# A change to a kernel

A Trainium2 kernel in raw Bass. Each change is traced through the code before it is run; then its result is given, and at the end why.

## The inputs

The reference program's inputs, by name, type and shape:

~~~text
L0_attn_x: float32 [16, 512, 128]
L0_attn_Wq: float32 [128, 128]
L0_attn_Wk: float32 [128, 128]
L0_attn_Wv: float32 [128, 128]
L0_ffn_gate_w: float32 [128, 8]
L0_ffn_gate_b: float32 [8]
L0_ffn_w1: float32 [8, 128, 512]
L0_ffn_b1: float32 [8, 512]
L0_ffn_w2: float32 [8, 512, 128]
L0_ffn_b2: float32 [8, 128]
L1_attn_W_qkv: float32 [384, 128]
L1_ffn_router_W: float32 [128, 8]
L1_ffn_router_b: float32 [8]
L1_ffn_W1: float32 [8, 128, 512]
L1_ffn_b1: float32 [8, 512]
L1_ffn_W2: float32 [8, 512, 128]
L1_ffn_b2: float32 [8, 128]
~~~

## The kernel

This version passes the check below. Parts that the changes do not touch are left out, as marked.

~~~python
from contextlib import ExitStack
import concourse.bass as bass
from concourse import mybir
P = 128
ALU = mybir.AluOpType
ACT = mybir.ActivationFunctionType
AX = mybir.AxisListType
F32 = mybir.dt.float32
F16 = mybir.dt.float16
I32 = mybir.dt.int32
U32 = mybir.dt.uint32
RSQRT_SEED = 0x5F3759DF
NEWTON = 3
def past(engine, sem, value):
    if not (isinstance(value, int) and value <= 0):
        engine.wait_ge(sem, value)
def in_pairs(engine, n, body, peeled=1):
    for b in range(2 * peeled):
        body(b, b // 2, b % 2)
    with engine.Fori(peeled, n // 2 - 1) as j:
# ... lines 21 to 24 left out
def within(b, n):
    return not isinstance(b, int) or 0 <= b < n
def build(nc, x_d, wq_d, wk_d, wv_d, gate_w, gate_b, ew1, eb1, ew2, eb2, wqkv_d, router_w, router_b,
          fw1, fb1, fw2, fb2, out_d):
    NB, TB, D = x_d.shape
    E, _, FF = ew1.shape
    NH = 16
    DH = D // NH
    K = TB // P
    NT = NB * K
    NU = NB // 2
    NJ = NU // 2
    KU = 2 * K
    KH = K // 2
    C = FF // P
# ... lines 40 to 46 stand in the diff
    MTP = MT + 1
    LN_EPS, L2_EPS, K_EPS = 1e-5, 1e-12, 1e-6
    QK_SCALE = float(D) ** -0.5
    KV_SCALE = float(DH) ** -0.5
# ... lines 51 to 63 stand in the diff
        w2_16 = sb("w2_16", [P, E, 2, C, D], F16)
        b1_rows = sb("b1_rows", [2 * E * C, P], F32)
        b1 = sb("b1", [P, 2, E, C], F32)
        b2_rows = sb("b2_rows", [2 * E, D], F32)
        b2_16 = sb("b2_16", [2 * E, 2, D], F16)
        b2 = sb("b2", [2, 2, E, D], F16)
        w_in = sb("w_in", [P, 2, 2, FF], F32)
# ... lines 71 to 78 left out
        xg = sb("xg", [P, RING, 2, RW], F32)
        wsmall = xg[:, :, :, :].rearrange("p s t n -> p (s t n)")[:, 0:6 * D].rearrange(
            "p (i n) -> p i n", i=6)
        m16 = sb("m16", [P, 2, D], F16)
        wv16 = sb("wv16", [P, 2, D], F16)
        wqkv16 = sb("wqkv16", [P, 2, 3 * D], F16)
# ... lines 85 to 91 stand in the diff
        nw_y = sb("nw_y", [P, 2 * KU], F32)
        nw_a = sb("nw_a", [P, 2 * KU], F32)
        shift = sb("shift", [P, 2 * KU], F32)
        lg = sb("lg", [P, NT, E], F32)
        best = sb("best", [P, NT], F32)
        expert = sb("expert", [P, NT], F32)
        second = sb("second", [P, NT // 2], F32)
        gate = sb("gate", [P, NT], F32)
        onehot = sb("onehot", [P, NT, E], F16)
        small = sb("small", [P, 8, E], F32)
        smalli = sb("smalli", [P, 2, E], I32)
        tile_expert = sb("tile_expert", [P, MTP], I32)
        pos = sb("pos", [P, NT], U32)
        token = sb("token", [P, NT], U32)
        tv = sb("tv", [P, 4 * 2 * TB // 2], F32)
        t16 = tv[:, 0:2 * TB].bitcast(F16).rearrange("p (b h n) -> p b h n", b=2, h=2)
        xnf = tv[:, :].rearrange("p (b k d) -> p b k d", b=2, k=KU)
        v16 = tv[:, 2 * TB:4 * TB].bitcast(F16).rearrange("p (b h k n) -> p b h k n", b=2, h=2, k=K)
        prob = sb("prob", [P, 2, TB], F32)
        pt16 = sb("pt16", [P, 2, 2, K, P], F16)
        nmax = sb("nmax", [P, K], F32)
        rsum = sb("rsum", [P, K], F32)
# ... lines 114 to 120 stand in the diff
        ks = sb("ks", [P, 1], F32)
        ss = sb("ss", [P, 2, 3, KH * 2 * NH], F32)
        half30 = sb("half30", [P, 1], F32)
        rdn = sb("rdn", [P, K, NH], F32)
        xgt = sb("xgt", [P, 2, 2, TS], F16)
        h32 = pt16[:, :, :, :, :].rearrange("p a b k n -> p (a b k n)").bitcast(F32).rearrange(
# ... lines 127 to 140 stand in the diff
        s_small = sem("s_small")
        s_b2 = sem("s_b2")
        s_x = [sem(f"s_x{p}") for p in range(2)]
# ... lines 144 to 157 stand in the diff
                ["under_top", "gate_e", "gate"]]
        L = [{n: sem(f"{n}_{l}") for n in NAMES + ONLY[l]} for l in range(2)]
        LIN = {n: sem(f"lin_{n}") for n in ["qkv", "sq_v", "step", "rstep", "rdn", "r0", "qn", "exp", "sp", "kv", "qt", "kvs",
                                            "qts", "out", "att"]}
        def xnt(b):
# ... lines 163 to 177 stand in the diff
            src = t[bass.ds(2 * u, 2)] if not isinstance(u, int) else t[2 * u:2 * u + 2]
            return src.rearrange("o (k p) d -> p (o k) d", p=P)
        def weights_high(engine, copy, l, e, j, p):
            def of(t):
                return t[:, bass.ds(e, 1)] if not isinstance(e, int) else t[:, e:e + 1]
            S = L[l]
            engine.wait_ge(S[f"w1_in{p}"], 16 * (j + 1))
            copy(of(w1_16)[:, :, 0, :], w_in[:, p, 0:1, :]).then_inc(S["w1_hi"], 1)
            engine.wait_ge(S[f"w2_in{p}"], 16 * (j + 1))
            copy(of(w2_16).rearrange("p o h c d -> p o h (c d)")[:, :, 0, :], w_in[:, p, 1:2, :]).then_inc(S["w2_hi"], 1)
        def experts_of(engine, first, n):
            src = (tile_expert[0:1, first:first + n] if isinstance(first, int)
                   else tile_expert[0:1, bass.ds(first, n)])
            _, values = nc.values_load_multi_w_load_instructions(
                src, engines=[engine.engine], min_val=0, max_val=E - 1,
                skip_runtime_bounds_check_because="the routing clamps them to the number of experts")
            return [bass.ds(value, 1) for value in values]
        block = ctx.enter_context(nc.Block())
        @block.sync
# ... lines 197 to 203 stand in the diff
                S = L[l]
                past(sp_, S["w1_lo"], e - 1)
                sp_.dma_start(w_in[:, p, 0, :], of(w1).rearrange("o d f -> d (o f)")).then_inc(S[f"w1_in{p}"], 16)
                past(sp_, S["w2_lo"], e - 1)
# ... lines 208 to 218 stand in the diff
                sp_.dma_start(wsmall[:, i, :], w).then_inc(s_small, 16)
            sp_.dma_start(wsmall[:, 3:6, :], wqkv_d.rearrange("(g o) d -> o g d", g=3)).then_inc(s_small, 16)
            for l, (w, b) in enumerate(((gate_w, gate_b), (router_w, router_b))):
                sp_.dma_start(rw32[:, l, :], w).then_inc(s_small, 16)
                sp_.dma_start(rbias[:, l, :], b.rearrange("(o e) -> o e", o=1).to_broadcast([P, E])).then_inc(s_small, 16)
            for l, b in enumerate((eb1, fb1)):
                sp_.dma_start(b1_rows[l * E * C:(l + 1) * E * C, :], b.rearrange("e (c p) -> (e c) p", p=P)).then_inc(
                    s_small, 16)
            for l, b in enumerate((eb2, fb2)):
                sp_.dma_start(b2_rows[l * E:l * E + E, :], b).then_inc(s_b2, 16)
            weights = (ew1, ew2)
            for u in range(2):
                load_x(0, 2 + u, 1, u)
            for e in range(2):
                load_expert(0, e, 0, e, *weights)
            with sp_.Fori(1, NJ - 1) as j:
                for p in range(2):
                    load_x(0, 2 * j + 2 + p, j + 1, p)
                for p in range(2):
                    load_expert(0, 2 * j + p, j, p, *weights)
            for p in range(2):
                load_expert(0, E - 2 + p, NJ - 1, p, *weights)
# ... lines 241 to 248 stand in the diff
            sp_.dma_start(b2[:, :, :, :], b2_d).then_inc(s_b2_in, 16)
            def experts(l):
                def rows(t, s):
                    part = t[bass.ds(s * TS, TS)] if not isinstance(s, int) else t[s * TS:s * TS + TS]
                    return part.rearrange("(t p) n -> p t n", p=P)
                def step(s, j, r):
                    past(sp_, L[l][f"st{r}"], 32 * j)
                    src = rows_d[l][bass.ds(s * TS, TS)] if not isinstance(s, int) else rows_d[l][s * TS:s * TS + TS]
                    sp_.dma_start(xg[:, r, :, :], src.rearrange("(t p) n -> p t n", p=P)).then_inc(
                        L[l][f"ld{r}"], 16)
                for i in range(8):
                    sp_.wait_ge(L[l][f"scat{i}"], 16 * NT // 8)
                for s in range(RING):
                    step(s, 0, s)
                with sp_.Fori(1, MT // RING) as j:
                    for r in range(RING):
                        step(RING * j + r, j, r)
                for s in range(MT // RING * RING, MT):
                    step(s, s // RING, s % RING)
                for r in range(RING):
                    sp_.wait_ge(L[l][f"st{r}"], 32 * len(range(r, MT, RING)))
            experts(0)
            weights = (fw1, fw2)
            for j in range(2):
                for p in range(2):
                    load_x(1, 2 * j + p, j, p)
            for e in range(2):
                load_expert(1, e, 0, e, *weights)
            with sp_.Fori(1, NJ - 1) as j:
                for p in range(2):
                    load_x(1, 2 * j + 2 + p, j + 1, p)
                for p in range(2):
                    load_expert(1, 2 * j + p, j, p, *weights)
            for p in range(2):
                load_expert(1, E - 2 + p, NJ - 1, p, *weights)
            experts(1)
# ... lines 285 to 299 stand in the diff
                   allow_small_or_imprecise_dtypes=True).then_inc(s_const, 1)
            g.iota(token[:].bitcast(I32), [[P, NT]], base=0, channel_multiplier=1).then_inc(s_const, 1)
            pool.wait_ge(s_const, 11)
            g.affine_select(out=ident32[:], in_=ident32[:], compare_op=ALU.not_equal, fill=1.0, base=0,
                            pattern=[[-1, P]], channel_multiplier=1).then_inc(s_const, 1)
            g.affine_select(out=before16[:], in_=ones16[:], compare_op=ALU.is_gt, fill=0.0, base=0,
                            pattern=[[1, P]], channel_multiplier=-1).then_inc(s_const, 1)
            hm = headmask[:, :].rearrange("p (h d) -> p h d", h=NH)
            g.affine_select(out=hm, in_=hm, compare_op=ALU.is_ge, fill=0.0, base=0,
                            pattern=[[-DH, NH], [0, DH]], channel_multiplier=1).then_inc(s_const, 1)
            g.affine_select(out=headcol[:], in_=headcol[:], compare_op=ALU.is_ge, fill=0.0, base=0,
                            pattern=[[-DH, NH]], channel_multiplier=1).then_inc(s_const, 1)
            pool.wait_ge(s_const, 15)
            g.affine_select(out=hm, in_=hm, compare_op=ALU.is_ge, fill=0.0, base=DH - 1,
                            pattern=[[DH, NH], [0, DH]], channel_multiplier=-1).then_inc(s_const, 1)
# ... lines 315 to 321 stand in the diff
                S = L[l]
                w1o = of(w1_16)
                w2o = of(w2_16).rearrange("p o h c d -> p o h (c d)")
                pool.wait_ge(S["w1_hi"], e + 1)
                g.tensor_tensor(w1o[:, :, 1, :], w_in[:, p, 0:1, :], w1o[:, :, 0, :], ALU.subtract).then_inc(
                    S["w1_lo"], 1)
                pool.wait_ge(S["w2_hi"], e + 1)
                g.tensor_tensor(w2o[:, :, 1, :], w_in[:, p, 1:2, :], w2o[:, :, 0, :], ALU.subtract).then_inc(
                    S["w2_lo"], 1)
            def norm_stage(l):
                S = L[l]
                def body(j):
                    if within(j - 1, NJ):
                        weights_low(l, 2 * j - 1, 1)
                    for p in range(2):
# ... lines 337 to 339 left out
                        g.tensor_tensor(hl[:, :, 1, :], xnf[:, p, :, :], hl[:, :, 0, :], ALU.subtract).then_inc(
                            S["lo"], 1)
                    weights_low(l, 2 * j, 0)
                for j in range(NJ):
                    body(j)
                weights_low(l, E - 1, 1)
            def scatter(l):
                pool.wait_ge(L[l]["routed"], 3)
                pool.wait_ge(s_zeroed[l], 16)
                pool.wait_ge(s_const, 19)
                pool.wait_ge(L[l]["hi"], NU)
                pool.wait_ge(L[l]["lo"], NU)
                if l == 1:
                    pool.wait_ge(L[1]["gate"], 1)
                for t in range(NT):
                    if l == 0:
                        pool.wait_ge(L[0]["att"], t + 1)
                    else:
                        pool.wait_ge(LIN["att"], t // K + 1)
                    past(pool, L[l][f"scat{t % 8}"], 16 * (t // 8))
                    g.indirect_dma_start(rows_d[l][:, :], bass.IndirectOffsetOnAxis(pos[:, t:t + 1], 0),
# ... lines 361 to 375 stand in the diff
                experts(l)
        @block.scalar
        def _(act):
            a = nc.scalar
            def norm_stage(l):
                S = L[l]
# ... lines 382 to 388 stand in the diff
                                     bias=shift[:, n:n + 1]).then_inc(S["xn"], 1)
                def to_sbuf(u, p):
                    act.wait_ge(S["xt"], u + 1)
                    for i, b in enumerate((2 * u, 2 * u + 1)):
# ... lines 393 to 395 left out
                def body(j):
# ... lines 397 to 399 left out
                    if within(j - 1, NJ):
                        for p in range(2):
                            to_sbuf(2 * j - 2 + p, p)
                    if l == 1 and j < NJ - 1:
# ... lines 404 to 407 left out
                for j in range(NJ):
# ... lines 409 to 411 left out
                if l == 1:
                    experts_high(NJ - 1)
# ... lines 414 to 417 left out
            def attention():
# ... lines 419 to 431 left out
                def result(b, u, q):
                    act.wait_ge(S["rcp"], u + 1)
                    act.wait_ge(S["pv"], u + 1)
                    a.activation(att(b)[:, q, :], bank[:, 6, 0:D], ACT.Copy,
                                 scale=rden[:, q:q + 1]).then_inc(S["att"], 1)
# ... lines 437 to 439 left out
                def body(b, j, p):
                    for q in range(K):
                        u = K * b + q
                        if within(u - 2, NT):
                            result(b if q >= 2 else b - 1, u - 2, (q + 2) % K)
                        if within(u + 1, NT):
                            softmax_exp(u + 1, (q + 1) % K)
                        if q == 0 and within(b + 1, NB):
# ... lines 448 to 453 left out
                        if q == 2 and within(b + 1, NB):
                            v_high(b + 1, 1 - p)
                in_pairs(act, NB, body)
                result(NB - 1, NT - 2, 2)
                result(NB - 1, NT - 1, 3)
            def linear_attention():
# ... lines 460 to 469 left out
                def inv_norm(b, i):
# ... lines 471 to 473 left out
                    a.activation(r, ss[:, i, 0, :], ACT.Ln, scale=2.0 ** 30).then_inc(S["r0"], 1)
                    act.wait_ge(S["r0"], 3 * h + 1)
                    a.activation(r, r, ACT.Exp, scale=-0.5, bias=half30[:, 0:1]).then_inc(S["r0"], 1)
                    act.wait_ge(S["r0"], 3 * h + 2)
                    a.activation(ss[:, i, 2, :], r, ACT.Square).then_inc(S["r0"], 1)
                def softplus(b, i, p):
# ... lines 480 to 484 left out
                    a.activation(sp[:, p, KH * i:KH * i + KH, :], x, ACT.Ln, bias=1.0).then_inc(S["sp"], 1)
# ... lines 486 to 489 left out
                def body(b, j, p):
                    for i in range(2):
                        if within(b, NB):
                            inv_norm(b, i)
                        if i == 0 and within(b, NB):
                            front(b, 1, p)
                        if i == 1 and within(b + 1, NB):
                            front(b + 1, 0, 1 - p)
                        if i == 0 and within(b - 1, NB):
                            softplus(b - 1, 1, 1 - p)
                        if i == 1 and within(b, NB):
                            softplus(b, 0, p)
                        if i == 1 and within(b - 1, NB):
                            q_out(b - 1)
                front(0, 0, 0)
                in_pairs(act, NB, body)
                body(NB, 0, 0)
            def experts(l):
                S = L[l]
                def hidden(u, r, e):
                    for g in range(2):
                        act.wait_ge(S["up"], 2 * u + g + 1)
                        past(act, S["h_lo"], 2 * u - 1 + g)
                        for c in range(2):
                            n = 2 * g + c
                            a.activation(h32[:, g, c * TS:c * TS + TS],
                                         bank[:, 2 + 2 * (r % 2) + g, c * TS:c * TS + TS],
                                         ACT.Gelu if l == 0 else ACT.Relu,
                                         bias=b1[:, l, e, n:n + 1].rearrange("p o c -> p (o c)")).then_inc(S["h"], 1)
                        if g in HIGH_ON_ACT[l]:
                            past(act, S["down"], u - 1)
                            act.wait_ge(S["h"], 4 * u + 2 * g + 2)
                            a.activation(h16[:, r % 2, 0, 2 * g:2 * g + 2, :].rearrange("p c n -> p (c n)"),
                                         h32[:, g, :], ACT.Copy).then_inc(S["h_hi"], 1)
                def of_sum(u, r):
                    act.wait_ge(S["down"], u + 1)
                    past(act, S["y_v"], u - 1)
                    y = bank[:, 6 + r % 2, 0:2 * D].rearrange("p (t d) -> p t d", t=2)
                    if l == 0:
                        a.activation(act_y[:, r % 2, :, :], y, ACT.Tanh).then_inc(S["act_y"], 1)
# ... lines 530 to 536 stand in the diff
                e = experts_of(act, 0, TURN)
                for u in range(TURN):
                    hidden(u, u, e[u])
                    if u:
                        of_sum(u - 1, u - 1)
                with act.Fori(1, MT // TURN) as j:
# ... lines 543 to 559 left out
        def _(dve):
            v = nc.vector
            count = [0]
            def link(ins):
                count[0] += 1
                ins.then_inc(s_step, 1)
# ... lines 566 to 569 left out
            def small_weights():
# ... lines 571 to 575 left out
                link(v.tensor_scalar(wsmall[:, 0, :], bank[:, 4, 0:D], QK_SCALE, None, ALU.mult))
# ... lines 577 to 584 left out
                dve.wait_ge(s_prep_mm, 4)
                v.tensor_copy(b1[:, :, :, :].rearrange("p l e c -> p (l e c)"), bank[:, 7, 0:2 * E * C]).then_inc(s_prep, 1)
            def norm_stage(l):
                S = L[l]
                def statistics(j):
# ... lines 590 to 596 stand in the diff
                    dve.wait_ge(S["rstd"], NJ)
# ... lines 598 to 604 stand in the diff
                    if u < NU - 1:
                        dve.wait_ge(S["xn"], KU * (u + 1))
                    v.tensor_copy(unit_hl(u)[:, :, 0, :], xnf[:, p, :, :]).then_inc(S["hi"], 1)
                def body(j):
                    n = [0]
                    def step(ins, wait=True):
                        n[0] += 1
                        ins.then_inc(S["norm_step"], 1)
                        if wait:
                            dve.wait_ge(S["norm_step"], NORM_STEPS * j + n[0])
                    dve.wait_ge(S["stats"], 2 * KU * (j + 1))
                    for p in range(2):
                        for k in range(KU):
                            step(v.bn_aggr(mv[:, p, k, :], stats[:, p, k, :]), wait=p and k == KU - 1)
                    m = mv[:, :, :, :].rearrange("p a k t -> p (a k) t")
                    vv, y, w = nw_v[:], nw_y[:], nw_a[:]
                    past(dve, S["xn"], 2 * KU * j)
                    step(v.tensor_scalar(vv, m[:, :, 1], LN_EPS, None, ALU.add))
                    step(v.tensor_scalar(y.bitcast(I32), vv.bitcast(I32), -0.5, float(RSQRT_SEED), ALU.mult, ALU.add))
                    for _ in range(NEWTON):
                        step(v.tensor_tensor(w, y, y, ALU.mult))
                        step(v.scalar_tensor_tensor(out=w, in0=w, scalar=-0.5, in1=vv, op0=ALU.mult, op1=ALU.mult))
                        step(v.scalar_tensor_tensor(out=y, in0=w, scalar=1.5, in1=y, op0=ALU.add, op1=ALU.mult))
                    v.scalar_tensor_tensor(out=shift[:], in0=m[:, :, 0], scalar=-1.0, in1=y,
                                           op0=ALU.mult, op1=ALU.mult).then_inc(S["rstd"], 1)
# ... lines 630 to 632 left out
                    if within(j - 2, NJ):
                        for p in range(2):
                            keep_logits(2 * j - 4 + p, p)
                    if within(j + 1, NJ):
                        statistics(j + 1)
                    if j == NJ - 1:
# ... lines 639 to 645 left out
                def keep_logits(u, p):
                    dve.wait_ge(S["logits"], u + 1)
                    v.tensor_tensor(unit(lg, u), bank[:, 4 + p, 0:KU * E].rearrange("p (k e) -> p k e", k=KU),
                                    rbias[:, l, :].unsqueeze(1).to_broadcast([P, KU, E]), ALU.add).then_inc(S["lg"], 1)
                statistics(0)
                for j in range(NJ):
                    body(j)
                choose(l, 0)
                for u in range(NU - 4, NU):
# ... lines 655 to 660 stand in the diff
                values, one = lg[:, of, :], onehot[:, of, :]
                top_value, chosen = best[:, of], expert[:, of]
                mask = scratch[l][:, 0:NT // 2 * E].rearrange("p (t e) -> p t e", e=E)
                from_last_of_all = from_last[:].unsqueeze(1).to_broadcast(wide)
                def spread(t):
                    return t.unsqueeze(2).to_broadcast(wide)
                def top(out):
                    link(v.tensor_reduce(top_value, values, AX.X, ALU.max))
                    link(v.tensor_tensor(mask, values, spread(top_value), ALU.is_equal))
                    link(v.tensor_tensor(mask, mask, from_last_of_all, ALU.mult))
                    link(v.tensor_reduce(out, mask, AX.X, ALU.max))
                top(chosen)
                if l == 0:
                    link(v.tensor_tensor(mask, from_last_of_all, spread(chosen), ALU.is_equal))
                    link(v.scalar_tensor_tensor(out=values, in0=mask, scalar=-3.0e38, in1=values, op0=ALU.mult,
                                                op1=ALU.add))
# ... lines 677 to 681 left out
            def routing(l):
                S = L[l]
                tot, incl, rank = (scratch[l][:, n * NT * E:(n + 1) * NT * E] for n in range(3))
                cmp = scratch[l][:, 3 * NT * E:3 * NT * E + MTP * E].rearrange("p (t e) -> p t e", e=E)
# ... lines 686 to 692 left out
                def expert_starts():
                    dve.wait_ge(S["routed"], 2)
                    link(v.tensor_tensor_scan(incl, tot, tot, 0.0, ALU.add, ALU.max))
                    ends = inc_v[:, :, NT - 1]
# ... lines 697 to 699 left out
                    link(v.tensor_scalar(smalli[:, 0, :], n, float(TS - 1), None, ALU.add))
                    link(v.tensor_scalar(smalli[:, 1, :], smalli[:, 0, :], TS.bit_length() - 1, None,
                                         ALU.arith_shift_right))
                def expert_tiles():
                    link(v.tensor_copy(nt, smalli[:, 1, :]))
                    link(v.tensor_tensor_scan(tc, nt, nt, 0.0, ALU.add, ALU.max))
                    link(v.tensor_tensor(delta, tc, nt, ALU.subtract))
                    link(v.scalar_tensor_tensor(out=delta, in0=delta, scalar=float(TS), in1=start, op0=ALU.mult,
                                                op1=ALU.subtract))
                    link(v.tensor_tensor(incl, incl, tot, ALU.subtract))
                def token_slots():
                    link(v.tensor_tensor(inc_v, inc_v, delta.unsqueeze(2).to_broadcast([P, E, NT]), ALU.add))
                    te = incl.rearrange("p (e t) -> p t e", e=E)
                    tt = tot.rearrange("p (t e) -> p t e", e=E)
                    link(v.tensor_tensor(tt, te, rank.rearrange("p (t e) -> p t e", e=E), ALU.add))
                    link(v.tensor_tensor(tt, tt, onehot[:], ALU.mult))
                    with nc.allow_low_precision(reason="whole numbers below 2^24, summed in float32"):
                        v.tensor_reduce(pos[:], tt, AX.X, ALU.add).then_inc(S["routed"], 1)
                def tile_experts():
                    link(v.tensor_tensor(cmp, tile_no[:].unsqueeze(2).to_broadcast([P, MTP, E]),
                                         tc.unsqueeze(1).to_broadcast([P, MTP, E]), ALU.is_ge))
                    link(v.tensor_reduce(rank[:, 0:MTP], cmp, AX.X, ALU.add))
                    v.tensor_scalar(tile_expert[:], rank[:, 0:MTP], float(E - 1), None, ALU.min).then_inc(
                        S["routed"], 1)
# ... lines 724 to 730 stand in the diff
                def t_low(b, p):
                    dve.wait_ge(S["t_hi"], b + 1)
                    v.tensor_tensor(t16[:, p, 1, :], bank[:, 7, :], t16[:, p, 0, :], ALU.subtract).then_inc(S["t_lo"], 1)
                def v_low(b, p):
# ... lines 735 to 737 left out
                def row_max(u, q):
                    dve.wait_ge(S["score"], u + 1)
                    past(dve, S["expd"], u - 3)
                    v.tensor_reduce(nmax[:, q:q + 1], bank[:, q, :], AX.X, ALU.max, negate=True).then_inc(S["rmax"], 1)
# ... lines 742 to 748 left out
                def body(b, j, p):
                    for q in range(K):
                        u = K * b + q
                        if within(u + 2, NT):
                            row_max(u + 2, (q + 2) % K)
                        if q == 0 and within(b + 1, NB):
# ... lines 755 to 757 left out
                        v.reciprocal(rden[:, q:q + 1], rsum[:, q:q + 1]).then_inc(S["rcp"], 1)
# ... lines 759 to 762 left out
                        if q == 2 and within(b + 1, NB):
                            v_low(b + 1, 1 - p)
                        if isinstance(b, int) and b == 0:
                            stages[q]()
                in_pairs(dve, NB, body)
            def linear_attention():
                S = LIN
                st = S["step"]
                def front(b, i):
# ... lines 772 to 774 left out
                    v.tensor_reduce(norm2.rearrange("p (k h) -> p k h", k=KH),
                                    sq[:, i, :, :].rearrange("p k (h d) -> p k h d", d=DH), AX.X, ALU.add
                                    ).then_inc(st, 1)
                    dve.wait_ge(st, 4 * h + 1)
                    v.tensor_scalar(norm2, norm2, L2_EPS * L2_EPS, None, ALU.max).then_inc(st, 1)
                def normalise(b, i, p):
# ... lines 781 to 783 left out
                    v.scalar_tensor_tensor(out=w, in0=w, scalar=-0.5, in1=norm2, op0=ALU.mult,
                                           op1=ALU.mult).then_inc(st, 1)
                    dve.wait_ge(st, 4 * h + 3)
                    v.scalar_tensor_tensor(out=r, in0=w, scalar=1.5, in1=r, op0=ALU.add, op1=ALU.mult).then_inc(st, 1)
                    dve.wait_ge(st, 4 * h + 4)
                    dve.wait_ge(S["sq_v"], 2 * h + 2)
                    both = slice(KH * i, KH * i + KH)
                    v.tensor_tensor(qk_n[:, p, both, :].rearrange("p k (h d) -> p k h d", d=DH),
                                    bank[:, both, 0:2 * D].rearrange("p k (h d) -> p k h d", d=DH),
                                    r.rearrange("p (k h) -> p k h", k=KH).unsqueeze(3).to_broadcast(
                                        [P, KH, 2 * NH, DH]), ALU.mult).then_inc(S["qn"], 1)
                def state(b):
                    dve.wait_ge(S["kv"], b + 1)
                    rs = S["rstep"]
                    v.tensor_scalar(ks[:], bank[:, 4, D:D + 1], K_EPS, None, ALU.add).then_inc(rs, 1)
                    v.tensor_tensor(kvs[:, 0:D], bank[:, 4, 0:D], headmask[:], ALU.mult).then_inc(rs, 1)
                    dve.wait_ge(rs, 2 * b + 2)
                    v.tensor_scalar(kvs[:, D:D + NH], headcol[:], ks[:, 0:1], None, ALU.mult).then_inc(S["kvs"], 1)
                def result(b):
# ... lines 803 to 805 left out
                    v.reciprocal(rdn[:, :, :].rearrange("p (a k) h -> p a k h", a=2), o[:, :, :, D:D + NH]).then_inc(rd, 1)
                    dve.wait_ge(rd, b + 1)
                    dst = att(b)
                    for i in range(2):
                        both = slice(2 * i, 2 * i + 2)
                        ins = v.tensor_tensor(dst[:, both, :].rearrange("p k (h d) -> p k h d", d=DH),
                                              o[:, i, :, 0:D].rearrange("p k (h d) -> p k h d", d=DH),
                                              rdn[:, both, :].unsqueeze(3).to_broadcast([P, 2, NH, DH]), ALU.mult)
                    ins.then_inc(S["att"], 1)
                def body(b, j, p):
                    for i in range(2):
                        if within(b - 2, NB):
                            (state, result)[i](b - 2)
                        if within(b, NB):
                            normalise(b, i, p)
                        if i == 0 and within(b, NB):
                            front(b, 1)
                        if i == 1 and within(b + 1, NB):
                            front(b + 1, 0)
                        if isinstance(b, int) and b == 0:
# ... lines 826 to 831 left out
                in_pairs(dve, NB, body)
                body(NB, 0, 0)
                body(NB + 1, 0, 1)
            def experts(l):
                S = L[l]
                def turned(s, r):
                    dve.wait_ge(S["xg_t"], s + 1)
                    past(dve, S["up"], 2 * s - 2)
                    v.tensor_copy(xgt[:, r % 2, :, :],
                                  bank[:, r % 2, 0:TS].bitcast(F16).rearrange("p (h n) -> p h n", h=2)
                                  ).then_inc(S["xg_s"], 1)
                def hidden(u, r):
                    past(dve, S["down"], u - 1)
                    for g in range(2):
                        hi, lo = (h16[:, r % 2, n, 2 * g:2 * g + 2, :].rearrange("p c n -> p (c n)") for n in range(2))
                        if g in HIGH_ON_ACT[l]:
                            dve.wait_ge(S["h_hi"], len(HIGH_ON_ACT[l]) * u + g + 1)
                        else:
                            dve.wait_ge(S["h"], 4 * u + 2 * g + 2)
                            v.tensor_copy(hi, h32[:, g, :]).then_inc(S["h_hi_v"], 1)
# ... lines 852 to 870 stand in the diff
                    if within(s - 1, MT):
                        hidden(s - 1, r - 1)
                    if within(s - 2, MT):
                        of_sum(s - 2, j, r - 2)
                if l == 0:
                    for zeroed in s_zeroed:
                        dve.wait_ge(zeroed, 16)
                for s in range(TURN):
                    step(s, 0, s)
                with dve.Fori(1, MT // TURN) as j:
                    for r in range(TURN):
                        step(TURN * j + r, j, r)
                last = MT // TURN * TURN
                for s in range(last, MT + 2):
# ... lines 885 to 892 left out
        def _(pe):
# ... lines 894 to 899 left out
            pe.wait_ge(s_const, 18)
# ... lines 901 to 904 left out
            pe.transpose(bank[:, 7, 0:2 * E * C], b1_rows[:], ident32[0:2 * E * C, 0:2 * E * C]).then_inc(s_prep_mm, 1)
            def norm_stage(l):
# ... lines 907 to 927 left out
                def body(j):
                    if within(j - 1, NJ):
# ... lines 930 to 935 left out
                for j in range(NJ):
# ... lines 937 to 944 left out
            def attention():
# ... lines 946 to 984 left out
                def body(b, j, p):
                    for q in range(K):
                        u = K * b + q
                        if q == 0 and within(b + 1, NB):
                            t_of(b + 1)
                        if within(u + 2, NT):
# ... lines 991 to 995 left out
                        if q == 2 and within(b + 1, NB):
                            v_of(b + 1)
                        if within(u - 1, NT):
                            weigh(u - 1, (q + 3) % K, p if q else 1 - p)
                in_pairs(pe, NB, body)
                weigh(NT - 1, K - 1, 1)
            def linear_attention():
# ... lines 1003 to 1010 left out
                def state(b, p):
                    pe.wait_ge(S["sp"], 2 * b + 2)
                    past(pe, S["kvs"], b)
                    for k in range(K):
                        m = pe.matmul(bank[:, 4, 0:D + 2], sp[:, p, k, D:2 * D], v_one[:, p, k, :],
# ... lines 1016 to 1018 left out
                    for k in range(K):
                        m = pe.transpose(bank[:, 5, k * P:k * P + P], sp[:, p, k, 0:D], ident32[:])
# ... lines 1021 to 1030 left out
                def body(b, j, p):
                    for i in range(2):
                        if i == 0 and within(b, NB):
                            qkv(b, 1)
                        if i == 1 and within(b + 1, NB):
                            qkv(b + 1, 0)
                        if i == 0 and within(b - 2, NB):
                            read(b - 2)
                        if i == 1 and within(b - 1, NB):
# ... lines 1040 to 1043 left out
                in_pairs(pe, NB, body, peeled=2)
                body(NB, 0, 0)
                body(NB + 1, 0, 1)
            def experts(l):
                S = L[l]
                def turn(s, j, r):
                    pe.wait_ge(S[f"ld{r % RING}"], 16 * (2 * j + r // RING + 1))
                    past(pe, S["xg_s"], s - 1)
                    dst = bank[:, r % 2, 0:TS].bitcast(F16).rearrange("p (h t n) -> p h t n", h=2, t=2)
                    for h in range(2):
                        for t in range(2):
                            m = pe.transpose(dst[:, h, t, :], xg[:, r % RING, t, 0:D].bitcast(F16)[:, h * D:h * D + D], ident16[:])
                    m.then_inc(S["xg_t"], 1)
                def up(s, r, e):
                    pe.wait_ge(S["xg_s"], s + 1)
                    for g in range(2):
                        past(pe, S["h_lo"], 2 * s - 3 + g)
                        for c in range(2 * g, 2 * g + 2):
                            out = bank[:, 2 + 2 * (r % 2) + g, c % 2 * TS:c % 2 * TS + TS]
                            m = product(out, lambda h: w1_16[:, e, h, c * P:c * P + P], lambda h: xgt[:, r % 2, h, :])
                        m.then_inc(S["up"], 1)
                def down(s, r, e):
                    pe.wait_ge(S["h_lo"], 2 * s + 2)
                    past(pe, S["y_v"], s - 1)
                    for t in range(2):
                        out = bank[:, 6 + r % 2, t * D:t * D + D]
                        pe.matmul(out, ones16[0:2, :], b2[:, l, e, :].rearrange("h o d -> h (o d)"), start=True, stop=False)
                        for c in range(C):
                            m = product(out, lambda h: h16[:, r % 2, h, c, t * P:t * P + P],
                                        lambda h: w2_16[:, e, h, c, :], start=False, stop=c == C - 1)
                    m.then_inc(S["down"], 1)
# ... lines 1075 to 1083 left out
                for part in ("w1_lo", "w2_lo"):
                    pe.wait_ge(S[part], E)
# ... lines 1086 to 1121 left out
~~~

## The check

Each version is built for the chip and then run in the instruction-level simulator with its race detector on. The run must end, and the outputs must be finite and agree with the reference within bounds. A version can fail by a data race, a semaphore race, a deadlock, NaN or inf, wrong values, a read of memory that it has not written, or a refusal by the build. The simulator fills memory that was never written with NaN and refuses most reads of bytes that still belong to an earlier tile.

## Change 1, to the kernel above

~~~diff
--- before.py
+++ after.py
@@ -40,7 +40,8 @@
     TS = 2 * P
     MT = NT * P // TS + E - 1
     SLOTS = MT * TS
-    RW = 2 * D + 2
+    ID, GATE, X, ATT = D, D + 1, D + 2, 2 * D + 2
+    RW = 3 * D + 2
     ROW = 2 * RW
     RING = 6
     TURN = 2 * RING
@@ -51,13 +52,12 @@
     assert D == P and K == 4 and NB % 4 == 0 and C == 4 and NU == E
     rows_d = [nc.dram_tensor(f"sorted_rows_{l}", (SLOTS, RW), F32, kind="Internal").ap() for l in range(2)]
     b2_d = nc.dram_tensor("b2_halves", (2, 2, E, D), F16, kind="Internal").ap()
-    sums_d = out_d.rearrange("b t d -> (b t) d")
+    tokens_d = out_d.rearrange("b t d -> (b t) d")
     with ExitStack() as ctx:
         def sb(name, shape, dt):
             return ctx.enter_context(nc.sbuf_tensor(name, shape, dt))
         def sem(name):
             return ctx.enter_context(nc.semaphore(name))
-        x_sb = sb("x_sb", [P, NT, D], F32)
         rows = sb("rows", [P, NT, RW], F32)
         xnt_last = sb("xnt_last", [P, K, D], F32)
         w1_16 = sb("w1_16", [P, E, 2, FF], F16)
@@ -85,7 +85,6 @@
         rw32 = sb("rw32", [P, 2, E], F32)
         rw16 = sb("rw16", [P, 2, 2, E], F16)
         rbias = sb("rbias", [P, 2, E], F32)
-        work = sb("work", [P, 2, KU * D], F32)
         stats = sb("stats", [P, 2, KU, 6], F32)
         mv = sb("mv", [P, 2, KU, 2], F32)
         nw_v = sb("nw_v", [P, 2 * KU], F32)
@@ -114,7 +113,6 @@
         rden = sb("rden", [P, K], F32)
         qk_n = tv[:, :].rearrange("p (b k n) -> p b k n", b=2, k=K)
         sq = prob[:, :, :].rearrange("p a (k n) -> p a k n", k=KH)
-        sp = work[:, :, :].rearrange("p b (k n) -> p b k n", k=K)
         v_one = sb("v_one", [P, 2, K, D + 2], F32)
         q_t = pt16[:, 0, :, :, :].rearrange("p b k n -> p (b k n)").bitcast(F32)
         kvs = sb("kvs", [P, D + NH], F32)
@@ -127,14 +125,13 @@
             "p (a n) -> p a n", a=2)
         h16 = sb("h16", [P, 2, 2, C, TS], F16)
         y_sb = prob[:, :, :].rearrange("p a n -> p (a n)").rearrange("p (s t d) -> p s t d", t=2, d=D)
+        sp = h16[:, :, :, :, :].rearrange("p a b c n -> p (a b c n)").bitcast(F32).rearrange(
+            "p (b k n) -> p b k n", b=2, k=K)
         act_y = tv[:, 0:2 * TS].rearrange("p (s t d) -> p s t d", s=2, t=2)
-        scratch = [work[:, :, :].rearrange("p a n -> p (a n)"),
-                   h16[:, :, :, :, :].rearrange("p a b c n -> p (a b c n)").bitcast(F32)]
-        PER = SLOTS // P
-        REPEAT = min(n for n in range(1, PER + 1) if PER % n == 0 and PER // n * RW <= 2 * C * TS)
-        pad_rows = h16[:, :, :, :, :].rearrange("p a b c n -> p (a b c n)").bitcast(I32)[
-            :, 0:PER // REPEAT * RW].rearrange("p (r n) -> p r n", n=RW)
-        HIGH_ON_ACT = ((0, 1), (0,))
+        scratch = [h16[:, :, :, :, :].rearrange("p a b c n -> p (a b c n)").bitcast(F32),
+                   w_in[:, :, :, :].rearrange("p a b n -> p (a b n)")]
+        pad_row = sb("pad_row", [P, GATE], I32)
+        HIGH_ON_ACT = ((0,), (0,))
         bank = ctx.enter_context(nc.psum_tensor("bank", [P, 8, 512], F32))
         s_const = sem("s_const")
         s_zeroed = [sem(f"s_zeroed{l}") for l in range(2)]
@@ -144,14 +141,13 @@
         s_prep = sem("s_prep")
         s_prep_mm = sem("s_prep_mm")
         s_step = sem("s_step")
-        s_sums = sem("s_sums")
         s_b2_16 = sem("s_b2_16")
         s_b2_in = sem("s_b2_in")
         NORM_STEPS = 2 * KU + 2 + 3 * NEWTON
         NAMES = ["w1_in0", "w2_in0", "w1_in1", "w2_in1", "w1_hi", "w2_hi", "w1_lo", "w2_lo",
                  "stats", "norm_step", "rstd", "xn", "hi", "lo", "xt", "xts", "logits", "lg", "onehot", "routed", "rank",
                  "scat0", "scat1", "scat2", "scat3", "scat4", "scat5", "scat6", "scat7",
-                 "xg_t", "xg_s", "up", "h", "h_hi", "h_hi_v", "h_lo", "down", "act_y", "y_att", "y_v"
+                 "xg_t", "xg_s", "up", "h", "h_hi", "h_hi_v", "h_lo", "down", "act_y", "silu", "y_att", "y_v"
                  ] + [f"ld{r}" for r in range(RING)] + [f"st{r}" for r in range(RING)]
         ONLY = [["t_mm", "t_hi", "t_lo", "v_mm", "v_hi", "v_lo", "score", "rmax", "expd", "rcp", "pt", "pt_hi",
                  "pt_lo", "pv", "att"],
@@ -163,15 +159,17 @@
             if isinstance(b, int) and b == NB - 1:
                 v = xnt_last[:, :, :]
             else:
-                v = rows[:, K * b + K:K * b + 2 * K, D:2 * D] if isinstance(b, int) else \
-                    rows[:, bass.ds(K * b + K, K), D:2 * D]
+                v = rows[:, K * b + K:K * b + 2 * K, ATT:RW] if isinstance(b, int) else \
+                    rows[:, bass.ds(K * b + K, K), ATT:RW]
             return v.bitcast(F16).rearrange("p k (h n) -> p h k n", h=2)
         def att(b):
-            return tiles(rows, b)[:, :, D:2 * D]
+            return tiles(rows, b)[:, :, ATT:RW]
         def tiles(t, b):
             return t[:, bass.ds(K * b, K)] if not isinstance(b, int) else t[:, K * b:K * b + K]
         def unit(t, u):
             return t[:, bass.ds(KU * u, KU)] if not isinstance(u, int) else t[:, KU * u:KU * u + KU]
+        def unit_x(u):
+            return unit(rows, u)[:, :, X:X + D]
         def unit_hl(u):
             return unit(rows, u)[:, :, 0:D].bitcast(F16).rearrange("p k (h d) -> p k h d", h=2)
         def unit_rows(t, u):
@@ -197,7 +195,7 @@
         def _(sp_):
             def load_x(l, u, j, p):
                 past(sp_, s_x[p], 16 * (NJ * l + j))
-                sp_.dma_start(unit(x_sb, u), unit_rows(out_d if l else x_d, u)).then_inc(s_x[p], 16)
+                sp_.dma_start(unit_x(u), unit_rows(out_d if l else x_d, u)).then_inc(s_x[p], 16)
             def load_expert(l, e, j, p, w1, w2):
                 def of(t):
                     return t[bass.ds(e, 1)] if not isinstance(e, int) else t[e:e + 1]
@@ -208,11 +206,8 @@
                 sp_.dma_start(w_in[:, p, 1, :].rearrange("p (c d) -> p c d", c=C),
                               of(w2).rearrange("o (c p) d -> p (o c) d", p=P)).then_inc(S[f"w2_in{p}"], 16)
             def fill_rows(l):
-                n = PER // REPEAT * RW
-                sp_.dma_start(rows_d[l].bitcast(I32).rearrange("(p a r) d -> p a (r d)", p=P, a=1).rearrange(
-                    "p a (c n) -> p (a c) n", n=n),
-                    pad_rows.rearrange("p (o r) n -> p o (r n)", o=1).to_broadcast([P, REPEAT, n])
-                    ).then_inc(s_zeroed[l], 16)
+                sp_.dma_start(rows_d[l].bitcast(I32).rearrange("(p r) d -> p r d", p=P)[:, :, 0:GATE],
+                              pad_row[:, :].unsqueeze(1).to_broadcast([P, SLOTS // P, GATE])).then_inc(s_zeroed[l], 16)
             for u in range(2):
                 load_x(0, u, 0, u)
             for i, w in enumerate((wq_d, wk_d, wv_d)):
@@ -241,8 +236,6 @@
             sp_.wait_ge(s_const, 2)
             fill_rows(0)
             fill_rows(1)
-            sp_.dma_start(out_d.rearrange("b (h t) d -> (b h) (t d)", h=P // NB),
-                          x_d.rearrange("b (h t) d -> (b h) (t d)", h=P // NB)).then_inc(s_sums, 16)
             sp_.wait_ge(s_b2_16, 1)
             sp_.dma_start(b2_d.rearrange("h l e d -> (l e) h d"), b2_16[:, :, :]).then_inc(s_b2_in, 16)
             sp_.wait_ge(s_b2_in, 16)
@@ -285,15 +278,15 @@
         @block.gpsimd
         def _(pool):
             g = nc.gpsimd
-            g.memset(pad_rows, 0).then_inc(s_const, 1)
+            g.memset(pad_row[:], 0).then_inc(s_const, 1)
             pool.wait_ge(s_const, 1)
-            g.memset(pad_rows[:, :, 2 * D:2 * D + 1], NT * P).then_inc(s_const, 1)
+            g.memset(pad_row[:, ID:GATE], NT * P).then_inc(s_const, 1)
             g.memset(ones16[:], 1.0).then_inc(s_const, 1)
             g.memset(ident32[:], 0.0).then_inc(s_const, 1)
             g.memset(headmask[:], KV_SCALE).then_inc(s_const, 1)
             g.memset(headcol[:], 1.0).then_inc(s_const, 1)
             g.memset(v_one[:], 1.0).then_inc(s_const, 1)
-            g.memset(rows[:, :, 2 * D + 1:RW], 0.0).then_inc(s_const, 1)
+            g.memset(rows[:, :, GATE:GATE + 1], 0.0).then_inc(s_const, 1)
             g.iota(from_last[:], [[-1, E]], base=E, channel_multiplier=0,
                    allow_small_or_imprecise_dtypes=True).then_inc(s_const, 1)
             g.iota(tile_no[:], [[1, MTP]], base=0, channel_multiplier=0,
@@ -315,7 +308,7 @@
             g.affine_select(out=headcol[:], in_=headcol[:], compare_op=ALU.is_ge, fill=0.0, base=DH - 1,
                             pattern=[[DH, NH]], channel_multiplier=-1).then_inc(s_const, 1)
             g.tensor_copy(ident16[:], ident32[:]).then_inc(s_const, 1)
-            g.tensor_copy(rows[:, :, 2 * D:2 * D + 1].bitcast(U32), token[:].unsqueeze(2)).then_inc(s_const, 1)
+            g.tensor_copy(rows[:, :, ID:ID + 1].bitcast(U32), token[:].unsqueeze(2)).then_inc(s_const, 1)
             def weights_low(l, e, p):
                 def of(t):
                     return t[:, bass.ds(e, 1)] if not isinstance(e, int) else t[:, e:e + 1]
@@ -361,15 +354,12 @@
                                          rows[:, t, :], None).then_inc(L[l][f"scat{t % 8}"], 16)
             def experts(l):
                 S = L[l]
-                if l == 0:
-                    pool.wait_ge(s_sums, 16)
                 for s in range(MT):
                     pool.wait_ge(S["y_v"], s + 1)
                     for t in range(2):
-                        to = xg[:, s % RING, t, 2 * D:2 * D + 1].bitcast(U32)
-                        g.indirect_dma_start(sums_d, bass.IndirectOffsetOnAxis(to, 0), y_sb[:, s % 4, t, :], None,
-                                             bounds_check=NT * P - 1, oob_is_err=False, compute_op=ALU.add
-                                             ).then_inc(S[f"st{s % RING}"], 16)
+                        to = xg[:, s % RING, t, ID:ID + 1].bitcast(U32)
+                        g.indirect_dma_start(tokens_d, bass.IndirectOffsetOnAxis(to, 0), y_sb[:, s % 4, t, :], None,
+                                             bounds_check=NT * P - 1, oob_is_err=False).then_inc(S[f"st{s % RING}"], 16)
             for l in range(2):
                 norm_stage(l)
                 scatter(l)
@@ -382,7 +372,7 @@
                 def normalised(u, j, p):
                     act.wait_ge(S["rstd"], j + 1)
                     past(act, S["lo"], u - 1)
-                    x = unit(x_sb, u)
+                    x = unit_x(u)
                     for k in range(KU):
                         n = p * KU + k
                         a.activation(xnf[:, p, k, :], x[:, k, :], ACT.Identity, scale=nw_y[:, n:n + 1],
@@ -530,7 +520,7 @@
                     else:
                         for t in range(2):
                             a.activation(act_y[:, r % 2, t, :], y[:, t, :], ACT.Silu,
-                                         scale=xg[:, r % RING, t, 2 * D + 1:RW]).then_inc(S["act_y"], 1)
+                                         scale=xg[:, r % RING, t, GATE:GATE + 1]).then_inc(S["act_y"], 1)
                 nc.scalar.preload_act_table_set("gelu_and_others" if l == 0 else "silu_and_others")
                 act.wait_ge(s_prep, 7)
                 act.wait_ge(S["routed"], 4)
@@ -590,7 +580,7 @@
                     for p in range(2):
                         u = 2 * j + p
                         dve.wait_ge(s_x[p], 16 * (NJ * l + j + 1))
-                        x = unit(x_sb, u)
+                        x = unit_x(u)
                         for k in range(KU):
                             v.bn_stats(stats[:, p, k, :], x[:, k, :]).then_inc(S["stats"], 1)
                 def normalised(u):
@@ -598,7 +588,7 @@
                     dve.wait_ge(S["lo"], u - 1)
                     for k in range(KU):
                         n = KU + k
-                        ins = v.tensor_scalar(xnf[:, 1, k, :], unit(x_sb, u)[:, k, :], nw_y[:, n:n + 1],
+                        ins = v.tensor_scalar(xnf[:, 1, k, :], unit_x(u)[:, k, :], nw_y[:, n:n + 1],
                                               shift[:, n:n + 1], ALU.mult, ALU.add)
                     link(ins)
                 def high(u, p):
@@ -655,6 +645,8 @@
                     keep_logits(u, u % 2)
             def choose(l, half):
                 S = L[l]
+                if l == 1:
+                    dve.wait_ge(S["w2_lo"], E)
                 dve.wait_ge(S["lg"], NU // 2 * (half + 1))
                 of = slice(half * NT // 2, (half + 1) * NT // 2)
                 wide = [P, NT // 2, E]
@@ -724,7 +716,7 @@
                     if l == 1:
                         dve.wait_ge(S["gate_e"], 1)
                         link(v.tensor_reduce(gate[:], lg[:], AX.X, ALU.add))
-                        v.reciprocal(rows[:, :, 2 * D + 1], gate[:]).then_inc(S["gate"], 1)
+                        v.reciprocal(rows[:, :, GATE], gate[:]).then_inc(S["gate"], 1)
                 return counts, expert_starts, expert_tiles, token_slots, tile_experts
             def attention():
                 S = L[0]
@@ -852,19 +844,18 @@
                             dve.wait_ge(S["h_hi_v"], u + 1)
                         v.tensor_tensor(lo, h32[:, g, :], hi, ALU.subtract).then_inc(S["h_lo"], 1)
                 def of_sum(u, j, r):
-                    out, rows_att = y_sb[:, r % 4, :, :], xg[:, r % RING, :, D:2 * D]
+                    out, rows_x, rows_att = y_sb[:, r % 4, :, :], xg[:, r % RING, :, X:X + D], xg[:, r % RING, :, ATT:RW]
                     free = S[f"st{(r - 4) % RING}"]
                     past(dve, free, 32 * (2 * j + (r - 4) // RING + 1))
+                    dve.wait_ge(S["act_y"], (l + 1) * (u + 1))
                     if l == 0:
-                        dve.wait_ge(S["act_y"], u + 1)
-                        v.tensor_tensor(out, bank[:, 6 + r % 2, 0:2 * D].rearrange("p (t d) -> p t d", t=2), rows_att,
-                                        ALU.mult).then_inc(S["y_att"], 1)
-                        dve.wait_ge(S["y_att"], u + 1)
-                        v.scalar_tensor_tensor(out=out, in0=act_y[:, r % 2, :, :], scalar=1.0, in1=out, op0=ALU.add,
-                                               op1=ALU.mult).then_inc(S["y_v"], 1)
-                    else:
-                        dve.wait_ge(S["act_y"], 2 * u + 2)
-                        v.tensor_tensor(out, act_y[:, r % 2, :, :], rows_att, ALU.mult).then_inc(S["y_v"], 1)
+                        v.scalar_tensor_tensor(out=out, in0=act_y[:, r % 2, :, :], scalar=1.0,
+                                               in1=bank[:, 6 + r % 2, 0:2 * D].rearrange("p (t d) -> p t d", t=2),
+                                               op0=ALU.add, op1=ALU.mult).then_inc(S["silu"], 1)
+                        dve.wait_ge(S["silu"], u + 1)
+                    v.tensor_tensor(out, act_y[:, r % 2, :, :] if l else out, rows_att, ALU.mult).then_inc(S["y_att"], 1)
+                    dve.wait_ge(S["y_att"], u + 1)
+                    v.tensor_tensor(out, out, rows_x, ALU.add).then_inc(S["y_v"], 1)
                 def step(s, j, r):
                     if within(s, MT):
                         turned(s, r)
~~~

### Trace

1. Hunks in diff order.
   - RW becomes 3D+2 = 386, with columns ID=128, GATE=129, X=130..257, ATT=258..385.
   - `x_sb` and `work` are removed, and `tokens_d` replaces `sums_d`.
   - `sp` moves to `h16`. `scratch` becomes `[h16, w_in]`, and `pad_row` is [P,129].
   - `HIGH_ON_ACT[0]` becomes `(0,)`.
   - `s_sums` goes and `silu` is added for each layer.
   - `xnt`, `att` and `unit_x` index the new columns, and x loads land in `rows`.
   - `fill_rows` writes only columns 0:GATE, and the copy of x into `out_d` is removed.
   - Pool memsets move, and the final scatter becomes a plain write.
   - `choose(1)` gains a wait on `w2_lo`.
   - `of_sum` adds x itself.

2. Space and shapes. `x_sb` (NT·512 bytes per partition) leaves and `rows` grows by the same amount. `work` frees 2·8·128·4 = 8192 bytes. `xg` grows by 6·2·128·4 = 6144 and `pad_row` adds 516, so the total falls by 1532 bytes. `h16` holds 2·2·4·256 halves = 2048 floats. `sp` needs 2·4·256 = 2048 and fits. `w_in` is [2,2,512] = 2048 floats, the size that `work` had as scratch. Semaphores grow by one net, and a count near 155 stays below the 256 on the core, of which some are reserved.

3. Constants. `g.memset(pad_row[:], 0)` is followed by a wait for 1 and then the ID memset. The increments up to the iotas are still eight plus three, matching `wait_ge(s_const, 11)`. `sp_.wait_ge(s_const, 2)` can be met only after both pad writes, since they are the first two instructions on Pool that raise it, and Pool's compute increments come in order.

4. x in `rows`. The first loads write columns X only, while Pool's GATE memset and ID copy touch columns 129 and 128, so they are disjoint. Could layer 1's load overwrite x while layer 0's row scatter still reads it? `experts(0)` on the sync queue first waits `scat{i}` at 16·NT/8 for all eight. It then waits all `st{r}`, and only after that does `load_x(1, ...)` run. Those waits also put every layer 0 write of `out_d` before its reload.

5. Is x loaded before scatter 0 reads it? `scatter` waits `hi` and `lo` at NU. These follow `xn`, `rstd` and the statistics, which wait `s_x[p]` at 16·(NJ·l+j+1). The chain covers every unit.

6. `out_d` no longer receives x beforehand. Every token ID occurs once among the routed rows, so a plain write covers all tokens. Pad IDs are NT·P against `bounds_check=NT * P - 1`, so those rows are dropped. The Trainium skill's DMA page makes repeated destination indices unsafe, but valid ones are unique here. Removing `s_sums` removes its only purpose, the ordering after the copy.

7. `h16` as scratch 0. `choose(0)` and `routing(0)` use it on VectorE. ScalarE's first `h16` write in `experts(0)` comes after `routed` ≥ 4, and `pad_rows` no longer lives there. As `sp`, it is written in layer 1 after the reloads, which follow all stores and hence all `down` products. Experts 1 write `h16` only after `up`. The Trainium skill's TensorE page states that matmuls start and complete in program order, so `up` comes after the last reads of `sp`. Routing 1 now uses `w_in`, so it does not meet `sp`.

8. `w_in` as scratch 1. Does `w2_lo` ≥ E cover the `w1` reads too? Pool issues `w1_lo` before `w2_lo` for each expert. Each Q7 core takes its share in order, and completion needs all eight cores, so the last `w2_lo` also follows the `w1` subtraction. The high copies come before via `w1_hi` and `w2_hi`. No later load writes `w_in`.

9. Can that wait deadlock? Take NU=8, NJ=4. VectorE stands in `choose(1,0)` with logits 0..3 kept. Pool's last low parts need ScalarE's `experts_high(3)`, printed after the loop. In body(3) ScalarE's `to_sbuf` takes units 4 and 5, needing `xt` ≥ 6. PE may hold at logits for 6 until `lg` advances, but unit 4 and 5 transposes belong before that. The last `hi` writes and PE's order are left out, so no cycle is visible and none can be excluded entirely.

10. Hidden stage, layer 0. For u=0, ScalarE does group 0 and raises `h_hi` to 1, and VectorE waits 1·0+0+1. Group 1 waits `h` ≥ 4, copies, then waits `h_hi_v` ≥ 1. A middle u=12 gives 13 and 13. Slot reuse is held by `past(..., S["down"], u - 1)` on both engines.

11. `of_sum`. Layer 0 waits `act_y` ≥ u+1, layer 1 ≥ 2u+2, matching one and two activations. The STT takes one SBUF and one PSUM input, which is legal on VectorE. It waits `silu` u+1, multiplies, waits `y_att` u+1, adds x, then raises `y_v`. At u=0, 12 and MT-1 each semaphore reaches exactly u+1. Bank 6+r%2 is rewritten only after `y_v` ≥ s-1, and the ScalarE read precedes `act_y`. The ring slot is held until `st`, which follows `y_v`. For r-2 = -2, slot -2 mod 6 = 4 equals (12j-2) mod 6.

12. Pad rows. `fill_rows` leaves GATE, X and ATT unwritten in pad slots of `rows_d`, and (E-1)·256 such slots exist. The loads read whole rows, so NaN enters `xg`. PE transposes only columns 0:D, which are zeroed, so no NaN crosses partitions. The Silu scale, the product with `rows_att` and the sum with `rows_x` are per partition and row, so NaN stays in pad rows of `y_sb`. The dropped index keeps it out of `out_d`. The open point is whether the simulator objects to the intermediate NaN or to the DRAM read. The memset of GATE in SBUF shows care for one unwritten column, but the printed lines do not settle the DRAM case.

13. Weighing. The arithmetic is equivalent, and the reused buffers are ordered by `w2_lo`, `routed`, `scat` and `st`. The riskiest new access is the load of partly filled pad rows. `bounds_check=NT * P - 1, oob_is_err=False` keeps their values away from the output. The forecast is a pass. The main reservation is a NaN on the way, with the unseen order around `choose(1, 0)` behind it.

Verdict before the run: it passes the check (chance of passing: 66 in 100).

### Result

The version produced NaN or inf.

~~~text
NonfiniteError: sorted_rows_0 has 31354 nan elements, 31.729679404145077%
~~~

## Trying a fix

Step 12 found it: 31354 is 122 × 257, the columns `GATE`, X and ATT of 122 pad rows in a 256-row load of `sorted_rows_0` (98816 = 256 × 386 elements). `fill_rows` must zero the whole row for both layers, because `step` loads whole rows.

~~~diff
--- before.py
+++ after.py
@@ -131,5 +131,5 @@
         scratch = [h16[:, :, :, :, :].rearrange("p a b c n -> p (a b c n)").bitcast(F32),
                    w_in[:, :, :, :].rearrange("p a b n -> p (a b n)")]
-        pad_row = sb("pad_row", [P, GATE], I32)
+        pad_row = sb("pad_row", [P, RW], I32)
         HIGH_ON_ACT = ((0,), (0,))
         bank = ctx.enter_context(nc.psum_tensor("bank", [P, 8, 512], F32))
@@ -207,6 +207,6 @@
                               of(w2).rearrange("o (c p) d -> p (o c) d", p=P)).then_inc(S[f"w2_in{p}"], 16)
             def fill_rows(l):
-                sp_.dma_start(rows_d[l].bitcast(I32).rearrange("(p r) d -> p r d", p=P)[:, :, 0:GATE],
-                              pad_row[:, :].unsqueeze(1).to_broadcast([P, SLOTS // P, GATE])).then_inc(s_zeroed[l], 16)
+                sp_.dma_start(rows_d[l].bitcast(I32).rearrange("(p r) d -> p r d", p=P),
+                              pad_row[:, :].unsqueeze(1).to_broadcast([P, SLOTS // P, RW])).then_inc(s_zeroed[l], 16)
             for u in range(2):
                 load_x(0, u, 0, u)
~~~

Every column of every slot is now written before the scatters, which wait for `s_zeroed`, so pad rows load as zeros with the ID NT·P. `pad_row` grows by 1028 bytes per partition, inside the 1532 that the change frees, and no semaphore count moves. The pad rows then give finite values that the bounds check drops. What remains is a fault hidden so far, above all in the left-out order around `choose(1, 0)`. Chance of passing: 82 in 100.

The patched version passed the check.

The pass confirms that the narrow fill was the fault, and that the patched version's use of `h16`, `w_in` and the added waits stands in the simulator; it was not run on a chip. The patch cures it for both layers and adds no order. It gives up only the change's narrow fill. A second DMA that fills columns `GATE:RW` would also do, if the scatters waited for it as well.

## Why change 1 failed

The rule that decides the case comes from the check and the error together: a NaN read on the way counts, not only one in an output. Before the change these slots were protected by `pad_rows`, whose rows had the full `RW` width.

By the code, a chip would keep stale bits in the same columns (not run). They stay in their own rows: PE transposes only `0:D`, the other uses are row by row, and `bounds_check=NT * P - 1, oob_is_err=False` drops the pad rows. Only the checker objects, so by the same reading the patch leaves a chip's outputs as they were.

The trace in hindsight. Step 12 had the exact bytes, then said "the printed lines do not settle the DRAM case". The stated check settles it: unwritten memory is filled with NaN, and NaN or a read of unwritten memory fails a version. The full-row `src` in `step` makes that read certain: with the NU=8 of step 9, the buffer has 9984 slots for 8192 routed rows, so 1792 are pads. Step 12 also took the memset of GATE in SBUF `rows` as a sign of care; it covers routed rows and no pad slot. Step 13 kept a NaN on the way as its main reservation, but rested its forecast on the values not reaching `out_d`, which answers the chip's question and not the checker's.

The recounted sums hold: -1532 bytes for the change, 2048 floats, eight plus three increments. Step 9 left a possible cycle around `choose(1, 0)`; the patched version keeps that wait unchanged and passed.

To carry over. When a change narrows a fill or widens the rows of a DRAM buffer, compare the columns filled with the columns every later load reads, for slots that no scatter reaches. Harmless downstream use does not save a read that the checker itself rejects.
